# Four stacked blocks: cross-attention decoder, recurrent time mixing, bias-key attention, masked cross-attention

A Trainium2 kernel in Tile, and a series of changes to it. Each change is traced through the code, then its result is given.

The kernel keeps the activations of four groups of 512 tokens in SBUF, feature-major, and updates them in place through four layers. The tensor engine does the projections, the attention products and the sums inside `norm`; the scalar engine does the table functions, and the vector and GpSimd engines share the elementwise work. In layers 0, 1 and 3 each group is a generator, and `interleave` emits the instructions of at most two groups in turn, the next one starting at least `lag` steps after the one before. Weights pass through five slots of tag `w`, and matmul outputs go to four single banks of tag `b1` and two double banks of tag `b2`. All semaphores and slot waits come from tile dependencies: a tile takes a slot at its first write and gives it back after its last access.

## The inputs

The reference program's inputs, by name, type and shape:

~~~text
x: float32 [32, 64, 256]
ctx_2048: float32 [32, 64, 256]
mask_1x1xSxS2_fc1: float32 [1, 1, 64, 64]
mask_Bx1xSxS2_ff1: float32 [32, 1, 64, 64]
mask_BxS2_bf1: bool [32, 64]
L0_xattn_ln1_s: float32 [256]
L0_xattn_ln1_b: float32 [256]
L0_xattn_w_qkv: float32 [256, 768]
L0_xattn_b_qkv: float32 [768]
L0_xattn_w_ao: float32 [256, 256]
L0_xattn_b_ao: float32 [256]
L0_xattn_ln2_s: float32 [256]
L0_xattn_ln2_b: float32 [256]
L0_xattn_w_q: float32 [256, 256]
L0_xattn_b_q: float32 [256]
L0_xattn_w_kv: float32 [256, 512]
L0_xattn_b_kv: float32 [512]
L0_xattn_w_co: float32 [256, 256]
L0_xattn_b_co: float32 [256]
L0_xattn_ln3_s: float32 [256]
L0_xattn_ln3_b: float32 [256]
L0_xattn_w1: float32 [256, 1024]
L0_xattn_b1: float32 [1024]
L0_xattn_w2: float32 [1024, 256]
L0_xattn_b2: float32 [256]
L1_xattn_ln1_w: float32 [256]
L1_xattn_ln1_b: float32 [256]
L1_xattn_ln2_w: float32 [256]
L1_xattn_ln2_b: float32 [256]
L1_xattn_maa_x: float32 [256]
L1_xattn_maa_w1: float32 [256, 160]
L1_xattn_maa_w2: float32 [5, 32, 256]
L1_xattn_maa_stack: float32 [1, 5, 256]
L1_xattn_time_decay: float32 [256]
L1_xattn_td_w1: float32 [256, 64]
L1_xattn_td_w2: float32 [64, 256]
L1_xattn_u: float32 [32, 8, 1]
L1_xattn_Wr: float32 [256, 256]
L1_xattn_Wk: float32 [256, 256]
L1_xattn_Wv: float32 [256, 256]
L1_xattn_Wg: float32 [256, 256]
L1_xattn_Wo: float32 [256, 256]
L1_xattn_gn_w: float32 [256]
L1_xattn_gn_b: float32 [256]
L1_xattn_ffn_maa_k: float32 [256]
L1_xattn_ffn_maa_r: float32 [256]
L1_xattn_Wfk: float32 [256, 256]
L1_xattn_Wfr: float32 [256, 256]
L1_xattn_Wfv: float32 [256, 256]
L2_xattn_ln1_scale: float32 [256]
L2_xattn_ln1_offset: float32 [256]
L2_xattn_wq1: float32 [256, 2048]
L2_xattn_bq1: float32 [2048]
L2_xattn_wk1: float32 [256, 2048]
L2_xattn_bk1: float32 [2048]
L2_xattn_wv1: float32 [256, 2048]
L2_xattn_bv1: float32 [2048]
L2_xattn_wo1: float32 [2048, 256]
L2_xattn_bo1: float32 [256]
L2_xattn_bias_k1: float32 [1, 1, 16, 128]
L2_xattn_bias_v1: float32 [1, 1, 16, 128]
L2_xattn_ln2_scale: float32 [256]
L2_xattn_ln2_offset: float32 [256]
L2_xattn_wq2: float32 [256, 2048]
L2_xattn_bq2: float32 [2048]
L2_xattn_wk2: float32 [256, 2048]
L2_xattn_bk2: float32 [2048]
L2_xattn_wv2: float32 [256, 2048]
L2_xattn_bv2: float32 [2048]
L2_xattn_wo2: float32 [2048, 256]
L2_xattn_bo2: float32 [256]
L2_xattn_bias_k2: float32 [1, 1, 16, 128]
L2_xattn_bias_v2: float32 [1, 1, 16, 128]
L2_xattn_ln_mlp_scale: float32 [256]
L2_xattn_ln_mlp_offset: float32 [256]
L2_xattn_w_fc1: float32 [256, 1024]
L2_xattn_b_fc1: float32 [1024]
L2_xattn_w_fc2: float32 [1024, 256]
L2_xattn_b_fc2: float32 [256]
L3_xattn_ln1_w: float32 [256]
L3_xattn_ln1_b: float32 [256]
L3_xattn_q_w: float32 [256, 256]
L3_xattn_q_b: float32 [256]
L3_xattn_k_w: float32 [256, 256]
L3_xattn_k_b: float32 [256]
L3_xattn_v_w: float32 [256, 256]
L3_xattn_v_b: float32 [256]
L3_xattn_cproj_w: float32 [256, 256]
L3_xattn_cproj_b: float32 [256]
L3_xattn_ln2_w: float32 [256]
L3_xattn_ln2_b: float32 [256]
L3_xattn_fc_w: float32 [256, 1024]
L3_xattn_fc_b: float32 [1024]
L3_xattn_proj_w: float32 [1024, 256]
L3_xattn_proj_b: float32 [256]
~~~

## The kernel

This version passes the check below.

~~~python
import math
from contextlib import ExitStack
import concourse.bass as bass
import concourse.tile as tile
from concourse import mybir
from concourse._compat import with_exitstack
F32 = mybir.dt.float32
U8 = mybir.dt.uint8
AF = mybir.ActivationFunctionType
ALU = mybir.AluOpType
AX = mybir.AxisListType
P = 128
B, S, D = 32, 64, 256
NT = B * S
G = 4
GT = NT // G
GB = B // G
NC = D // P
EPS = 1e-05
FMAX = 3.4028234663852886e38
WSLOT = 2048
C_ID, C_ONES, C_HB, C_HB8, C_SEL, C_GAT, C_M0, C_M1 = 0, 128, 256, 384, 512, 1536, 2560, 2561
C_N = 2562
VECS = [
    ("L0_xattn_ln1_s", 2), ("L0_xattn_ln1_b", 2), ("L0_xattn_b_qkv", 6), ("L0_xattn_b_ao", 2),
    ("L0_xattn_ln2_s", 2), ("L0_xattn_ln2_b", 2), ("L0_xattn_b_q", 2), ("L0_xattn_b_kv", 4),
    ("L0_xattn_b_co", 2), ("L0_xattn_ln3_s", 2), ("L0_xattn_ln3_b", 2), ("L0_xattn_b1", 8),
    ("L0_xattn_b2", 2),
    ("L1_xattn_ln1_w", 2), ("L1_xattn_ln1_b", 2), ("L1_xattn_ln2_w", 2), ("L1_xattn_ln2_b", 2),
    ("L1_xattn_maa_x", 2), ("L1_xattn_maa_stack", 10), ("L1_xattn_time_decay", 2),
    ("L1_xattn_u", 2), ("L1_xattn_gn_w", 2), ("L1_xattn_gn_b", 2), ("L1_xattn_ffn_maa_k", 2),
    ("L1_xattn_ffn_maa_r", 2),
    ("L2_xattn_ln1_scale", 2), ("L2_xattn_ln1_offset", 2), ("L2_xattn_bq1", 16),
    ("L2_xattn_bk1", 16), ("L2_xattn_bo1", 2), ("L2_xattn_bias_k1", 16), ("L2_xattn_bias_v1", 16),
    ("L2_xattn_ln2_scale", 2), ("L2_xattn_ln2_offset", 2), ("L2_xattn_bq2", 16),
    ("L2_xattn_bk2", 16), ("L2_xattn_bo2", 2), ("L2_xattn_bias_k2", 16), ("L2_xattn_bias_v2", 16),
    ("L2_xattn_ln_mlp_scale", 2), ("L2_xattn_ln_mlp_offset", 2), ("L2_xattn_b_fc1", 8),
    ("L2_xattn_b_fc2", 2),
    ("L3_xattn_ln1_w", 2), ("L3_xattn_ln1_b", 2), ("L3_xattn_q_b", 2), ("L3_xattn_k_b", 2),
    ("L3_xattn_v_b", 2), ("L3_xattn_cproj_b", 2), ("L3_xattn_ln2_w", 2), ("L3_xattn_ln2_b", 2),
    ("L3_xattn_fc_b", 8), ("L3_xattn_proj_b", 2),
]
VAT, _n = {}, 0
for _name, _c in VECS:
    VAT[_name] = _n
    _n += _c
NV = _n
L0A, L0B, L0C, L0D, L1A, L1B, L1C, L2A = 0, 1, 2, 3, 4, 5, 6, 7
L2F1, L2F2, L3A, L3B, L3C, NSLOT = 23, 24, 25, 26, 27, 28
@with_exitstack
def kernel_body(
    ctx: ExitStack,
    tc: tile.TileContext,
    xT: bass.AP,
    cT: bass.AP,
    s0: bass.AP,
    m_self: bass.AP,
    m_cross: bass.AP,
    m_key: bass.AP,
    vecs: bass.AP,
    vrow: bass.AP,
    wts: bass.AP,
    cst: bass.AP,
    out: bass.AP,
    upto: int = 4,
):
    nc = tc.nc
    V, A, PL, PE = nc.vector, nc.scalar, nc.gpsimd, nc.tensor
    cp = ctx.enter_context(tc.tile_pool(name="cp", bufs=1))
    xp = ctx.enter_context(tc.tile_pool(name="xp", bufs=1))
    wp = ctx.enter_context(tc.tile_pool(name="wp", bufs=5))
    lp = ctx.enter_context(tc.tile_pool(name="lp", bufs=2))
    ps1 = ctx.enter_context(tc.tile_pool(name="ps1", bufs=4, space=bass.MemoryType.PSUM))
    ps2 = ctx.enter_context(tc.tile_pool(name="ps2", bufs=2, space=bass.MemoryType.PSUM))
    def bank(name):
        return ps1.tile([P, 512], F32, tag="b1", name=name)
    def banks(name):
        return ps2.tile([P, 2, 512], F32, tag="b2", name=name)
    ct = cp.tile([P, C_N], F32, name="ct")
    nc.sync.dma_start(ct[:, :C_SEL], cst[:, :C_SEL])
    nc.sync.dma_start(ct[:, C_SEL:], cst[:, C_SEL:])
    vt = cp.tile([P, NV], F32, name="vt")
    nc.sync.dma_start(vt, vecs)
    eps = cp.tile([P, 1], F32, name="eps")
    V.memset(eps, EPS)
    ident = ct[:, C_ID : C_ID + P]
    ones = ct[:, C_ONES : C_ONES + P]
    hb = ct[:, C_HB : C_HB + P]
    hb8 = ct[:, C_HB8 : C_HB8 + P]
    m0 = ct[:, C_M0 : C_M0 + 1]
    m1 = ct[:, C_M1 : C_M1 + 1]
    def vec(name, i=0):
        at = VAT[name] + i
        return vt[:, at : at + 1]
    xs, cs = [], []
    for g in range(G):
        xg = xp.tile([P, NC, GT], F32, name=f"x{g}")
        nc.sync.dma_start(xg, xT[:, g])
        xs.append(xg)
        if g == 0:
            w_first = wp.tile([P, WSLOT], F32, tag="w", name="w_first")
            nc.sync.dma_start(w_first, wts[L0A])
    for g in range(G):
        cg = xp.tile([P, NC, GT], F32, name=f"c{g}")
        nc.gpsimd.dma_start(cg, cT[:, g])
        cs.append(cg)
    def slot(i):
        if i == L0A:
            return w_first
        w = wp.tile([P, WSLOT], F32, tag="w", name=f"w{i}")
        nc.sync.dma_start(w, wts[i])
        return w
    def linear(ps, w, at, n, m, y, k=NC, cols=P):
        for kc in range(k):
            o = at + kc * n + m * P
            PE.matmul(ps, w[:, o : o + cols], y[:, kc, :], start=(kc == 0), stop=(kc == k - 1))
    def norm(xg, mat, wname, bname, pool, nm, shared=True, y=None):
        xc = pool.tile([P, NC, GT], F32, tag="n_xc", name=f"xc_{nm}")
        sq = pool.tile([P, NC, GT], F32, tag="n_sq", name=f"sq_{nm}")
        if y is None:
            y = pool.tile([P, NC, GT], F32, tag="n_y", name=f"y_{nm}")
        if shared:
            mp = bank(f"mp_{nm}")
            for c in range(NC):
                PE.matmul(mp, mat, xg[:, c, :], start=(c == 0), stop=(c == NC - 1))
            V.tensor_tensor(xc, xg, mp.unsqueeze(1).to_broadcast([P, NC, GT]), ALU.subtract)
            A.activation(sq, xc, AF.Square)
            vp = bank(f"vp_{nm}")
            for c in range(NC):
                PE.matmul(vp, mat, sq[:, c, :], start=(c == 0), stop=(c == NC - 1))
            rs = pool.tile([P, GT], F32, tag="n_rs", name=f"rs_{nm}")
            A.activation(rs, vp, AF.Sqrt, bias=eps)
            V.reciprocal(rs, rs)
            PL.tensor_tensor(y, xc, rs.unsqueeze(1).to_broadcast([P, NC, GT]), ALU.mult)
        else:
            mp = banks(f"mp_{nm}")
            for c in range(NC):
                PE.matmul(mp[:, c, :], mat, xg[:, c, :], start=True, stop=True)
            V.tensor_tensor(xc, xg, mp, ALU.subtract)
            A.activation(sq, xc, AF.Square)
            vp = banks(f"vp_{nm}")
            for c in range(NC):
                PE.matmul(vp[:, c, :], mat, sq[:, c, :], start=True, stop=True)
            A.activation(sq, vp, AF.Sqrt, bias=eps)
            V.reciprocal(sq, sq)
            PL.tensor_tensor(y, xc, sq, ALU.mult)
        for c in range(NC):
            V.tensor_scalar(y[:, c, :], y[:, c, :], vec(wname, c), vec(bname, c), ALU.mult, ALU.add)
        return y
    def softmax(s, src, n, keys, pool, nm, scale=1.0):
        mx = pool.tile([P, n], F32, tag="sm_mx", name=f"mx_{nm}")
        V.tensor_reduce(mx, src, AX.X, ALU.max)
        mb = mx
        if len(src.shape) == 4:
            mb = mx.rearrange("p (a b) -> p a b", a=src.shape[1])
        to = s
        if len(src.shape) == 4:
            to = s.rearrange("p (a b) k -> p a b k", a=src.shape[1])
        V.tensor_tensor(to, src, mb.unsqueeze(len(mb.shape)).to_broadcast(list(src.shape)), ALU.subtract)
        A.activation(s, s, AF.Exp, scale=scale)
        sm = pool.tile([P, n], F32, tag="sm_sum", name=f"sm_{nm}")
        V.tensor_reduce(sm, s, AX.X, ALU.add)
        V.reciprocal(sm, sm)
        return sm
    def interleave(parts, lag, most=2):
        parts, going, turn = list(parts), [], lag
        while parts or going:
            if parts and len(going) < most and (turn >= lag or not going):
                going.append(parts.pop(0))
                turn = 0
            turn += 1
            for p in list(going):
                if next(p, True):
                    going.remove(p)
    def transposed(p, pool, nm):
        tp = bank(f"tp_{nm}")
        for bp in range(4):
            PE.transpose(tp[:, bp * P : (bp + 1) * P], p[:, 2 * bp : 2 * bp + 2, :], ident)
        pt = pool.tile([P, 4, P], F32, tag="pt", name=f"pt_{nm}")
        A.copy(pt.rearrange("p a b -> p (a b)"), tp)
        return pt
    def attn16(g, yq, ykv, wq, wk, wv, bq, bk, bv, masked, pool, nm):
        qb = pool.tile([P, NC, GB, 2, S], F32, tag="qb", name=f"qb_{nm}")
        kT = pool.tile([P, NC, GT], F32, tag="kT", name=f"kT_{nm}")
        v = pool.tile([P, 4, D], F32, tag="v", name=f"v_{nm}")
        oT = pool.tile([P, NC, GT], F32, tag="oT", name=f"oT_{nm}")
        for c in range(NC):
            qp = bank(f"qp_{nm}_{c}")
            linear(qp, wq[0], wq[1], wq[2], wq[3] + c, yq)
            qv = qp.rearrange("p (b q) -> p b q", b=GB)
            V.tensor_scalar(qb[:, c, :, 0, :], qv, bq[c], m0, ALU.add, ALU.mult)
            V.tensor_scalar(qb[:, c, :, 1, :], qv, bq[c], m1, ALU.add, ALU.mult)
            kp = bank(f"kp_{nm}_{c}")
            linear(kp, wk[0], wk[1], wk[2], wk[3] + c, ykv)
            A.activation(kT[:, c, :], kp, AF.Identity, bias=bk[c])
            yield
        for h in range(2):
            vp = bank(f"vp_{nm}_{h}")
            for i in range(2):
                bp = 2 * h + i
                for kc in range(NC):
                    o = wv[1] + kc * wv[2] + wv[3] * P
                    PE.matmul(
                        vp[:, i * D : (i + 1) * D], ykv[:, kc, bp * P : (bp + 1) * P],
                        wv[0][:, o : o + D], start=(kc == 0), stop=(kc == NC - 1),
                    )
            A.copy(v[:, 2 * h : 2 * h + 2, :].rearrange("p a d -> p (a d)"), vp)
        yield
        def weights(pr):
            c, rows = pr // 4, slice(32 * (pr % 4), 32 * (pr % 4) + 32)
            sp = bank(f"sp_{nm}_{pr}")
            for b in range(GB):
                PE.matmul(
                    sp[:, b * S : (b + 1) * S], qb[rows, c, b, :, :],
                    kT[rows, c, b * S : (b + 1) * S], start=True, stop=True,
                )
            s = pool.tile([P, GB, S], F32, tag="s", name=f"s_{nm}_{pr}", bufs=6)
            masked(s, sp.rearrange("p (b k) -> p b k", b=GB))
            rc = softmax(s, s, GB, S, pool, f"{nm}_{pr}")
            PL.tensor_tensor(s, s, rc.unsqueeze(2).to_broadcast([P, GB, S]), ALU.mult)
            return s
        def gathered(pr, s, pv):
            rows = slice(32 * (pr % 4), 32 * (pr % 4) + 32)
            pt = transposed(s, pool, f"{nm}_{pr}")
            for b2 in range(2):
                half = slice(64 * b2, 64 * b2 + 64)
                for bp in range(4):
                    PE.matmul(
                        pv[rows, b2, bp * P : (bp + 1) * P], v[half, bp, 32 * pr : 32 * pr + 32],
                        pt[half, bp, :], start=True, stop=True,
                    )
        def own(c, pv):
            pvv = pv.rearrange("p a (b h q) -> p (a b) h q", h=2, q=S)
            t = pool.tile([P, GB, S], F32, tag="ot", name=f"ot_{nm}_{c}")
            V.tensor_scalar(t, pvv[:, :, 0, :], m0, bv[c], ALU.mult, ALU.add)
            ov = oT[:, c, :].rearrange("p (b a q) -> p b a q", a=2, q=S)
            for b2 in range(2):
                V.scalar_tensor_tensor(
                    ov[:, :, b2, :], pvv[:, 4 * b2 : 4 * b2 + 4, 1, :], m1,
                    t[:, 4 * b2 : 4 * b2 + 4, :], ALU.mult, ALU.add,
                )
        ahead = [weights(0), weights(1)]
        yield
        for pr in range(8):
            if pr + 2 < 8:
                ahead.append(weights(pr + 2))
            if pr % 4 == 0:
                pv = banks(f"pv_{nm}_{pr}")
            gathered(pr, ahead.pop(0), pv)
            if pr % 4 == 3:
                own(pr // 4, pv)
            yield
        return oT
    def add_linear(xg, w, at, n, y, k, bias, nm):
        for m in range(NC):
            ps = bank(f"al_{nm}_{m}")
            linear(ps, w, at, n, m, y, k)
            if bias is None:
                V.tensor_tensor(xg[:, m, :], ps, xg[:, m, :], ALU.add)
            else:
                V.scalar_tensor_tensor(xg[:, m, :], ps, bias[m], xg[:, m, :], ALU.add, ALU.add)
    def mlp(xg, y, w1, w2, b1, b2, func, pool, nm):
        h = pool.tile([P, 8, GT], F32, tag="hm", name=f"hm_{nm}", bufs=1)
        for m in range(8):
            ps = bank(f"h_{nm}_{m}")
            linear(ps, w1, 0, 1024, m, y)
            A.activation(h[:, m, :], ps, func, bias=vec(b1, m))
            if m % 2:
                yield
        add_linear(xg, w2, 0, D, h, 8, [vec(b2, 0), vec(b2, 1)], nm)
    def cols(name, at=0):
        return [vec(name, at), vec(name, at + 1)]
    with ExitStack() as st:
        kp0 = st.enter_context(tc.tile_pool(name="kp0", bufs=1))
        p0 = st.enter_context(tc.tile_pool(name="p0", bufs=2))
        ms = kp0.tile([P, S], F32, name="ms")
        mc = kp0.tile([P, B, S], F32, name="mc")
        for h in range(2):
            nc.scalar.dma_start(ms[64 * h : 64 * h + 64, :], m_self)
            nc.gpsimd.dma_start(mc[64 * h : 64 * h + 64, :, :], m_cross)
        ns = kp0.tile([P, S], F32, name="ns")
        V.tensor_scalar(ns, ms, 10000.0, -10000.0, ALU.mult, ALU.add)
        V.tensor_scalar_mul(ms, ms, 0.25)
        ncr = kp0.tile([P, B, S], F32, name="ncr")
        V.tensor_scalar(ncr, mc, 10000.0, -10000.0, ALU.mult, ALU.add)
        V.tensor_scalar_mul(mc, mc, 0.25)
        wa, wb, wc, wd = slot(L0A), slot(L0B), slot(L0C), slot(L0D)
        def layer0(g):
            xg = xs[g]
            def mask_self(s, sp):
                V.tensor_tensor(s, sp, ms.unsqueeze(1).to_broadcast([P, GB, S]), ALU.mult)
                PL.tensor_tensor(s, s, ns.unsqueeze(1).to_broadcast([P, GB, S]), ALU.add)
            def mask_cross(s, sp):
                V.tensor_tensor(s, sp, mc[:, g * GB : (g + 1) * GB, :], ALU.mult)
                PL.tensor_tensor(s, s, ncr[:, g * GB : (g + 1) * GB, :], ALU.add)
            y = norm(xg, ones, "L0_xattn_ln1_s", "L0_xattn_ln1_b", lp, f"a{g}")
            bn = "L0_xattn_b_qkv"
            o = yield from attn16(
                g, y, y, (wa, 0, 768, 0), (wa, 0, 768, 2), (wa, 0, 768, 4),
                cols(bn, 0), cols(bn, 2), cols(bn, 4), mask_self, p0, f"a{g}",
            )
            add_linear(xg, wa, 1536, D, o, NC, cols("L0_xattn_b_ao"), f"a{g}")
            yield
            y = norm(xg, ones, "L0_xattn_ln2_s", "L0_xattn_ln2_b", lp, f"b{g}")
            bn = "L0_xattn_b_kv"
            o = yield from attn16(
                g, y, cs[g], (wb, 0, D, 0), (wb, 512, 512, 0), (wb, 512, 512, 2),
                cols("L0_xattn_b_q"), cols(bn, 0), cols(bn, 2), mask_cross, p0, f"b{g}",
            )
            add_linear(xg, wb, 1536, D, o, NC, cols("L0_xattn_b_co"), f"b{g}")
            yield
            y = norm(xg, ones, "L0_xattn_ln3_s", "L0_xattn_ln3_b", lp, f"c{g}")
            yield from mlp(xg, y, wc, wd, "L0_xattn_b1", "L0_xattn_b2", AF.Gelu_apprx_tanh, p0, f"c{g}")
        interleave([layer0(g) for g in range(G)], 14)
    if upto < 2:
        for g in range(G):
            nc.sync.dma_start(out[:, g], xs[g])
        return
    def bt(ap):
        return ap.rearrange("p (b t) -> p b t", b=GB)
    def cbt(ap):
        return ap.rearrange("p c (b t) -> p (c b) t", b=GB)
    def shift(sx, xa, cg, t):
        sv, xv = cbt(sx), cbt(xa)
        PL.tensor_tensor(sv[:, :, 1:], xv[:, :, :-1], xv[:, :, 1:], ALU.subtract)
        PL.tensor_tensor(sv[:, :, 0:1], cbt(cg)[:, :, t : t + 1], xv[:, :, 0:1], ALU.subtract)
    with tc.tile_pool(name="k1", bufs=1) as k1, tc.tile_pool(name="p1", bufs=2) as p1:
        s0t = k1.tile([P, NC, 8, B], F32, name="s0t")
        nc.scalar.dma_start(s0t, s0)
        wa, wb, wc = slot(L1A), slot(L1B), slot(L1C)
        def layer1(g):
            xg, cg = xs[g], cs[g]
            def big(tag, bufs=2):
                return p1.tile([P, NC, GT], F32, tag=tag, name=f"{tag}_{g}", bufs=bufs)
            xa = norm(xg, ones, "L1_xattn_ln1_w", "L1_xattn_ln1_b", lp, f"d{g}")
            sx = big("sx")
            shift(sx, xa, cg, 1)
            xx = big("xm", 4)
            for c in range(NC):
                V.scalar_tensor_tensor(
                    xx[:, c, :], sx[:, c, :], vec("L1_xattn_maa_x", c), xa[:, c, :], ALU.mult, ALU.add
                )
            t5 = p1.tile([P, GT], F32, tag="t5", name=f"t5_{g}")
            t5b = p1.tile([32, GT], F32, tag="t5b", name=f"t5b_{g}")
            ps = bank(f"t5p_{g}")
            linear(ps, wa, 0, 160, 0, xx)
            A.activation(t5, ps, AF.Tanh)
            ps = bank(f"t5bp_{g}")
            linear(ps[:32, :], wa, 0, 160, 1, xx, cols=32)
            A.activation(t5b, ps[:32, :], AF.Tanh)
            def mixed(f):
                xm = p1.tile([P, NC, GT], F32, tag="xm", name=f"xm_{g}_{f}", bufs=4)
                for c in range(NC):
                    mp = bank(f"mp_{g}_{f}_{c}")
                    if f < 4:
                        rows = slice(32 * f, 32 * f + 32)
                        PE.matmul(mp, wa[rows, 448 + c * P : 448 + (c + 1) * P], t5[rows, :], start=True, stop=True)
                    else:
                        PE.matmul(mp, wa[:32, 704 + c * P : 704 + (c + 1) * P], t5b, start=True, stop=True)
                    V.scalar_tensor_tensor(
                        xm[:, c, :], mp, vec("L1_xattn_maa_stack", 2 * f + c), sx[:, c, :], ALU.add, ALU.mult
                    )
                PL.tensor_tensor(xm, xm, xa, ALU.add)
                return xm
            yield
            xw = mixed(1)
            dw = p1.tile([64, GT], F32, tag="dw", name=f"dw_{g}")
            ps = bank(f"dwp_{g}")
            linear(ps[:64, :], wa, 320, 64, 0, xw, cols=64)
            A.activation(dw, ps[:64, :], AF.Tanh)
            ws = big("ws")
            PL.memset(cbt(ws)[:, :, 0:1], 0.0)
            for c in range(NC):
                ps = bank(f"wp_{g}_{c}")
                PE.matmul(ps, wa[:64, 960 + c * P : 960 + (c + 1) * P], dw, start=True, stop=True)
                e = p1.tile([P, GT], F32, tag="e", name=f"e_{g}_{c}")
                A.activation(e, ps, AF.Exp, bias=vec("L1_xattn_time_decay", c))
                A.activation(bt(ws[:, c, :])[:, :, 1:], bt(e)[:, :, :-1], AF.Exp, scale=-1.0)
            k, v, r, gt = big("k"), big("v"), big("r"), big("gt")
            yield
            xk = mixed(0)
            for c in range(NC):
                ps = bank(f"kp1_{g}_{c}")
                linear(ps, wb, 0, D, c, xk)
                A.copy(k[:, c, :], ps)
            yield
            xv = mixed(2)
            for c in range(NC):
                ps = bank(f"vp1_{g}_{c}")
                linear(ps, wb, 512, D, c, xv)
                A.copy(v[:, c, :], ps)
            yield
            xr = mixed(3)
            for c in range(NC):
                ps = bank(f"rp1_{g}_{c}")
                linear(ps, wb, 1024, D, c, xr)
                A.copy(r[:, c, :], ps)
            yield
            xgt = mixed(4)
            for c in range(NC):
                ps = bank(f"gp1_{g}_{c}")
                linear(ps, wb, 1536, D, c, xgt)
                A.activation(gt[:, c, :], ps, AF.Silu)
            yield
            for c in range(NC):
                op = bank(f"op_{g}_{c}")
                for j in range(8):
                    vj = bank(f"vj_{g}_{c}_{j}")
                    PE.matmul(vj, ct[:, C_SEL + j * P : C_SEL + (j + 1) * P], v[:, c, :], start=True, stop=True)
                    a = p1.tile([P, GT], F32, tag="a", name=f"a_{g}_{c}_{j}", bufs=3)
                    PL.tensor_copy(bt(a)[:, :, 0:1], s0t[:, c, j, g * GB : (g + 1) * GB].unsqueeze(2))
                    V.tensor_tensor(
                        bt(a)[:, :, 1:], bt(vj)[:, :, :-1], bt(k[:, c, :])[:, :, :-1], ALU.mult
                    )
                    V.tensor_tensor_scan(a, ws[:, c, :], a, 0.0, ALU.mult, ALU.add)
                    PL.tensor_tensor(a, a, r[:, c, :], ALU.mult)
                    PE.matmul(op, ct[:, C_GAT + j * P : C_GAT + (j + 1) * P], a, start=(j == 0), stop=(j == 7))
                    yield
                ruk = p1.tile([P, GT], F32, tag="ruk", name=f"ruk_{g}_{c}")
                V.scalar_tensor_tensor(ruk, r[:, c, :], vec("L1_xattn_u", c), k[:, c, :], ALU.mult, ALU.mult)
                bp = bank(f"bp_{g}_{c}")
                PE.matmul(bp, hb, ruk, start=True, stop=True)
                V.tensor_tensor(v[:, c, :], bp, v[:, c, :], ALU.mult)
                V.tensor_tensor(v[:, c, :], op, v[:, c, :], ALU.add)
            og = norm(v, hb8, "L1_xattn_gn_w", "L1_xattn_gn_b", lp, f"gn{g}", shared=False)
            PL.tensor_tensor(og, og, gt, ALU.mult)
            add_linear(xg, wc, 0, D, og, NC, None, f"d{g}")
            yield
            xa = norm(xg, ones, "L1_xattn_ln2_w", "L1_xattn_ln2_b", lp, f"e{g}")
            sx = big("sx")
            shift(sx, xa, cg, 0)
            xk, xr = big("xm", 4), big("xm", 4)
            for c in range(NC):
                V.scalar_tensor_tensor(
                    xk[:, c, :], sx[:, c, :], vec("L1_xattn_ffn_maa_k", c), xa[:, c, :], ALU.mult, ALU.add
                )
                V.scalar_tensor_tensor(
                    xr[:, c, :], sx[:, c, :], vec("L1_xattn_ffn_maa_r", c), xa[:, c, :], ALU.mult, ALU.add
                )
            yield
            kk, rr = big("k"), big("r")
            for c in range(NC):
                ps = bank(f"kk_{g}_{c}")
                linear(ps, wc, 512, D, c, xk)
                A.activation(kk[:, c, :], ps, AF.Relu)
                ps = bank(f"rr_{g}_{c}")
                linear(ps, wc, 1024, D, c, xr)
                A.activation(rr[:, c, :], ps, AF.Sigmoid)
            PL.tensor_tensor(kk, kk, kk, ALU.mult)
            for c in range(NC):
                ps = bank(f"kv_{g}_{c}")
                linear(ps, wc, 1536, D, c, kk)
                V.tensor_tensor(rr[:, c, :], ps, rr[:, c, :], ALU.mult)
            PL.tensor_tensor(xg, xg, rr, ALU.add)
        interleave([layer1(g) for g in range(G)], 12)
    if upto < 3:
        for g in range(G):
            nc.sync.dma_start(out[:, g], xs[g])
        return
    def bias_attn(a, qd, g, h, wqk, wvo, vb, pool):
        nm = f"{a}{qd}{g}"
        v = pool.tile([P, 4, 512], F32, tag="v2", name=f"v2_{nm}")
        for bp in range(4):
            ps = bank(f"v2p_{nm}_{bp}")
            for kc in range(NC):
                PE.matmul(
                    ps, cs[g][:, kc, bp * P : (bp + 1) * P], wvo[:, 512 * kc : 512 * kc + 512],
                    start=(kc == 0), stop=(kc == NC - 1),
                )
            V.tensor_tensor(v[:, bp, :], ps, vb, ALU.add)
        o = pool.tile([P, 4, GT], F32, tag="o2", name=f"o2_{nm}")
        for pp in range(2):
            q = pool.tile([P, 2, GT], F32, tag="q2", name=f"q2_{nm}_{pp}")
            k = pool.tile([P, 2, GB, S + 1], F32, tag="k2", name=f"k2_{nm}_{pp}")
            for h2 in range(2):
                hd = 4 * qd + 2 * pp + h2
                ps = bank(f"q2p_{nm}_{pp}_{h2}")
                linear(ps, wqk, 0, 512, 2 * pp + h2, h)
                A.activation(q[:, h2, :], ps, AF.Identity, bias=vec(f"L2_xattn_bq{a}", hd))
                ps = bank(f"k2p_{nm}_{pp}_{h2}")
                linear(ps, wqk, 1024, 512, 2 * pp + h2, cs[g])
                V.tensor_scalar_add(k[:, h2, :, :S], bt(ps), vec(f"L2_xattn_bk{a}", hd))
                PL.tensor_copy(
                    k[:, h2, :, S : S + 1],
                    vec(f"L2_xattn_bias_k{a}", hd).unsqueeze(1).to_broadcast([P, GB, 1]),
                )
            sp = banks(f"s2p_{nm}_{pp}")
            for b in range(GB):
                for h2 in range(2):
                    PE.matmul(
                        sp[64 * h2 : 64 * h2 + 64, b // 4, (b % 4) * (S + 1) : (b % 4 + 1) * (S + 1)],
                        q[:, h2, b * S : (b + 1) * S], k[:, h2, b, :], start=True, stop=True,
                    )
            s = pool.tile([P, GB, S + 1], F32, tag="s2", name=f"s2_{nm}_{pp}")
            src = sp[:, :, : 4 * (S + 1)].rearrange("p a (b k) -> p a b k", k=S + 1)
            rc = softmax(s, src, GB, S + 1, pool, f"{nm}_{pp}", scale=1.0 / math.sqrt(128.0))
            pn = pool.tile([P, GB, S], F32, tag="pn", name=f"pn_{nm}_{pp}")
            PL.tensor_tensor(pn, s[:, :, :S], rc.unsqueeze(2).to_broadcast([P, GB, S]), ALU.mult)
            pt = transposed(pn, pool, f"{nm}_{pp}")
            pv = [bank(f"pv2_{nm}_{pp}_{b2}") for b2 in range(2)]
            for h2 in range(2):
                hc = slice((2 * pp + h2) * P, (2 * pp + h2 + 1) * P)
                for bp in range(4):
                    for b2 in range(2):
                        half = slice(64 * b2, 64 * b2 + 64)
                        at = h2 * 256 + bp * S
                        PE.matmul(
                            pv[b2][:, at : at + S], v[half, bp, hc], pt[half, bp, h2 * S : (h2 + 1) * S],
                            start=True, stop=True,
                        )
            for h2 in range(2):
                hd = 4 * qd + 2 * pp + h2
                ov = o[:, 2 * pp + h2, :].rearrange("p (b a q) -> p b a q", a=2, q=S)
                bv = vec(f"L2_xattn_bias_v{a}", hd)
                src = [t[:, h2 * 256 : h2 * 256 + 256].rearrange("p (b q) -> p b q", q=S) for t in pv]
                A.activation(ov[:, :, 0, :], src[0], AF.Identity, bias=bv)
                V.tensor_scalar_add(ov[:, :, 1, :], src[1], bv)
        bo = cols(f"L2_xattn_bo{a}") if qd == 0 else None
        add_linear(xs[g], wvo, 1024, D, o, 4, bo, f"o2{nm}")
    for a in (1, 2):
        with tc.tile_pool(name=f"k2{a}", bufs=1) as k2, tc.tile_pool(name=f"p2{a}", bufs=2) as p2:
            hs = []
            for g in range(G):
                h = k2.tile([P, NC, GT], F32, name=f"h{a}{g}")
                norm(xs[g], ones, f"L2_xattn_ln{a}_scale", f"L2_xattn_ln{a}_offset", lp, f"f{a}{g}", y=h)
                hs.append(h)
            for qd in range(4):
                wqk = slot(L2A + 8 * (a - 1) + 2 * qd)
                wvo = slot(L2A + 8 * (a - 1) + 2 * qd + 1)
                at = slice(512 * qd, 512 * qd + 512)
                vb = p2.tile([P, 512], F32, tag="vb", name=f"vb_{a}_{qd}")
                vs = p2.tile([P, 512], F32, tag="vs", name=f"vs_{a}_{qd}")
                nc.sync.dma_start(vb, vrow[a - 1, 0:1, at].to_broadcast([P, 512]))
                nc.sync.dma_start(vs, vrow[a - 1, 1:2, at].to_broadcast([P, 512]))
                PL.tensor_tensor(vb, vb, vs, ALU.subtract)
                for g in range(G):
                    bias_attn(a, qd, g, hs[g], wqk, wvo, vb, p2)
    with tc.tile_pool(name="p2m", bufs=2) as p2:
        wa, wb = slot(L2F1), slot(L2F2)
        for g in range(G):
            y = norm(xs[g], ones, "L2_xattn_ln_mlp_scale", "L2_xattn_ln_mlp_offset", lp, f"h{g}")
            for _ in mlp(xs[g], y, wa, wb, "L2_xattn_b_fc1", "L2_xattn_b_fc2", AF.Gelu, p2, f"h{g}"):
                pass
    if upto < 4:
        for g in range(G):
            nc.sync.dma_start(out[:, g], xs[g])
        return
    with tc.tile_pool(name="k3", bufs=1) as k3, tc.tile_pool(name="p3", bufs=2) as p3:
        mu = k3.tile([P, NT], U8, name="mu")
        nc.scalar.dma_start(mu, m_key.to_broadcast([P, NT]))
        mk = k3.tile([P, B, S], F32, name="mk")
        V.tensor_scalar(mk.rearrange("p b k -> p (b k)"), mu, 1.0, FMAX, ALU.subtract, ALU.mult)
        wa, wb, wc = slot(L3A), slot(L3B), slot(L3C)
        def layer3(g):
            xg = xs[g]
            def mask_keys(s, sp):
                V.scalar_tensor_tensor(s, sp, 0.25, mk[:, g * GB : (g + 1) * GB, :], ALU.mult, ALU.add)
            y = norm(xg, ones, "L3_xattn_ln1_w", "L3_xattn_ln1_b", lp, f"i{g}")
            o = yield from attn16(
                g, y, cs[g], (wa, 0, D, 0), (wa, 512, D, 0), (wa, 1024, D, 0),
                cols("L3_xattn_q_b"), cols("L3_xattn_k_b"), cols("L3_xattn_v_b"), mask_keys, p3, f"i{g}",
            )
            add_linear(xg, wa, 1536, D, o, NC, cols("L3_xattn_cproj_b"), f"i{g}")
            yield
            y = norm(xg, ones, "L3_xattn_ln2_w", "L3_xattn_ln2_b", lp, f"j{g}")
            yield from mlp(xg, y, wb, wc, "L3_xattn_fc_b", "L3_xattn_proj_b", AF.Gelu_apprx_tanh, p3, f"j{g}")
            nc.sync.dma_start(out[:, g], xg)
        interleave([layer3(g) for g in range(G)], 8)
def _constants():
    import numpy as np
    c = np.zeros((P, C_N), np.float32)
    i = np.arange(P)
    head = i // 8
    same = head[:, None] == head[None, :]
    c[:, C_ID : C_ID + P] = np.eye(P)
    c[:, C_ONES : C_ONES + P] = 1.0 / D
    c[:, C_HB : C_HB + P] = same
    c[:, C_HB8 : C_HB8 + P] = same / 8.0
    for j in range(8):
        sel = same & ((i % 8) == j)[:, None]
        c[:, C_SEL + j * P : C_SEL + (j + 1) * P] = sel
        c[:, C_GAT + j * P : C_GAT + (j + 1) * P] = sel.T
    c[:, C_M0] = (i // 16) % 2 == 0
    c[:, C_M1] = (i // 16) % 2 == 1
    return c
def _layout(inputs):
    import numpy as np
    f = {k: np.asarray(v) for k, v in inputs.items()}
    def rows(w):
        return w.reshape(-1, P, w.shape[1]).transpose(1, 0, 2).reshape(P, -1)
    def tall(w):
        return np.concatenate([w, np.zeros((P - w.shape[0], w.shape[1]), w.dtype)], 0)
    def slot(*parts):
        w = np.concatenate(parts, 1)
        return np.concatenate([w, np.zeros((P, WSLOT - w.shape[1]), w.dtype)], 1)
    l0 = {k[9:]: v for k, v in f.items() if k.startswith("L0_xattn_")}
    l1 = {k[9:]: v for k, v in f.items() if k.startswith("L1_xattn_")}
    l2 = {k[9:]: v for k, v in f.items() if k.startswith("L2_xattn_")}
    l3 = {k[9:]: v for k, v in f.items() if k.startswith("L3_xattn_")}
    w2 = l1["maa_w2"]
    slots = [
        slot(rows(l0["w_qkv"]), rows(l0["w_ao"])),
        slot(rows(l0["w_q"]), rows(l0["w_kv"]), rows(l0["w_co"])),
        slot(rows(l0["w1"])),
        slot(rows(l0["w2"])),
        slot(rows(l1["maa_w1"]), rows(l1["td_w1"]), w2[:4].reshape(P, D), tall(w2[4]), tall(l1["td_w2"])),
        slot(*(rows(l1[n].T) for n in ("Wk", "Wv", "Wr", "Wg"))),
        slot(*(rows(l1[n].T) for n in ("Wo", "Wfk", "Wfr", "Wfv"))),
    ]
    for a in "12":
        for q in range(4):
            at = slice(512 * q, 512 * q + 512)
            slots.append(slot(rows(l2["wq" + a][:, at]), rows(l2["wk" + a][:, at])))
            slots.append(slot(rows(l2["wv" + a][:, at]), rows(l2["wo" + a][at])))
    slots += [
        slot(rows(l2["w_fc1"])),
        slot(rows(l2["w_fc2"])),
        slot(*(rows(l3[n]) for n in ("q_w", "k_w", "v_w", "cproj_w"))),
        slot(rows(l3["fc_w"])),
        slot(rows(l3["proj_w"])),
    ]
    def feature_major(x):
        return x.reshape(G, GT, NC, P).transpose(3, 0, 2, 1)
    ctx = f["ctx_2048"]
    arrays = {
        "xT": feature_major(f["x"]),
        "cT": feature_major(ctx),
        "s0": ctx[:, 2:10].reshape(B, NC, P, 8).transpose(2, 1, 3, 0),
        "m_self": f["mask_1x1xSxS2_fc1"].reshape(S, S),
        "m_cross": f["mask_Bx1xSxS2_ff1"].reshape(B, S, S).transpose(1, 0, 2),
        "m_key": np.ascontiguousarray(f["mask_BxS2_bf1"]).view(np.uint8).reshape(1, NT),
        "vecs": np.concatenate([f[n].reshape(-1, P).T for n, _ in VECS], 1),
        "vrow": np.stack([np.stack([l2[f"b{v}"].reshape(-1), l2[f"bias_v{a}"].reshape(-1)]) for a, v in (("1", "v1"), ("2", "v2"))]),
        "wts": np.stack(slots),
        "cst": _constants(),
    }
    return {k: np.ascontiguousarray(v) for k, v in arrays.items()}
def build(arrays, upto=4):
    import concourse.bacc as bacc
    nc = bacc.Bacc("TRN2", target_bir_lowering=False, num_devices=1)
    args = [
        nc.dram_tensor(f"in_{n}", a.shape, mybir.dt.from_np(a.dtype), kind="ExternalInput").ap()
        for n, a in arrays.items()
    ]
    args.append(nc.dram_tensor("out_0", (P, G, NC, GT), F32, kind="ExternalOutput").ap())
    with tile.TileContext(nc) as tc:
        kernel_body(tc, *args, upto=upto)
    return nc
def kernel(**inputs):
    from concourse.bass_utils import run_bass_kernel_spmd
    arrays = _layout(inputs)
    nc = build(arrays)
    r = run_bass_kernel_spmd(nc, [{f"in_{n}": a for n, a in arrays.items()}], core_ids=[0])
    got = r.results[0]["out_0"]
    return got.transpose(1, 3, 2, 0).reshape(B, S, D)
~~~

## The check

Each version is built for the chip and then run in the instruction-level simulator with its race detector on. The run must end, and the outputs must be finite and agree with the reference within bounds. A version can fail by a data race (a PSUM bank conflict among them), a semaphore race, a deadlock, NaN or inf, wrong values, a read of memory that it has not written, or a refusal by the build. The simulator fills memory that was never written with NaN and refuses most reads of bytes that still belong to an earlier tile. Tile gives a tile its slot at its first write; tiles of one tag take their slots in the order in which the code first writes them, while other ready work may be reordered; a deadlock over slots is found when the kernel is built.

## Change 1, to the kernel above

~~~diff
--- before.py
+++ after.py
@@ -373,7 +373,7 @@
             for c in range(NC):
                 ps = bank(f"wp_{g}_{c}")
                 PE.matmul(ps, wa[:64, 960 + c * P : 960 + (c + 1) * P], dw, start=True, stop=True)
-                e = p1.tile([P, GT], F32, tag="e", name=f"e_{g}_{c}")
+                e = p1.tile([P, GT], F32, tag="e", name=f"e_{g}_{c}", bufs=1)
                 A.activation(e, ps, AF.Exp, bias=vec("L1_xattn_time_decay", c))
                 A.activation(bt(ws[:, c, :])[:, :, 1:], bt(e)[:, :, :-1], AF.Exp, scale=-1.0)
             k, v, r, gt = big("k"), big("v"), big("r"), big("gt")
~~~

The change gives the tag `e`, the intermediate of the decay computation in `layer1`, one slot instead of the pool's two. Two things are to be checked: whether the second `A.activation` has read `e` into `ws` before the next `c` or group writes that slot, and whether a wait for that slot leaves the `b1` banks able to move on.

In one trip `A.activation(e, ps, AF.Exp, bias=...)` writes `e`, and the next line, which writes `ws[:, c, :]`, is its only reader. No `yield` stands between them, so the other group cannot put a write of `e` there. A slot is released only after all accessors of its tile, so the next `e` waits for that read. The tag `e` occurs on this one line, so its count is 1 everywhere.

While `wp_g_1` waits for the slot it keeps a `b1` bank. The slot is freed by the activation into `ws`, and `ws` already has its slot from the `PL.memset` above the loop. `ws` has two slots, and `most=2` admits a third group only after one has ended, with all its scans earlier in the code.

At this step the other group holds, in code order, one `op` across its `yield`. With both `wp` tiles that makes three of four banks, and what frees `e` needs no further bank. The wait ends.

Verdict: it passes the check.

Result: the version passed the check.

## Change 2, to the kernel above

~~~diff
--- before.py
+++ after.py
@@ -324,24 +324,24 @@
         sv, xv = cbt(sx), cbt(xa)
         PL.tensor_tensor(sv[:, :, 1:], xv[:, :, :-1], xv[:, :, 1:], ALU.subtract)
         PL.tensor_tensor(sv[:, :, 0:1], cbt(cg)[:, :, t : t + 1], xv[:, :, 0:1], ALU.subtract)
-    with tc.tile_pool(name="k1", bufs=1) as k1, tc.tile_pool(name="p1", bufs=2) as p1:
+    with tc.tile_pool(name="k1", bufs=1) as k1, tc.tile_pool(name="p1", bufs=1) as p1:
         s0t = k1.tile([P, NC, 8, B], F32, name="s0t")
         nc.scalar.dma_start(s0t, s0)
         wa, wb, wc = slot(L1A), slot(L1B), slot(L1C)
         def layer1(g):
             xg, cg = xs[g], cs[g]
-            def big(tag, bufs=2):
+            def big(tag, bufs=1):
                 return p1.tile([P, NC, GT], F32, tag=tag, name=f"{tag}_{g}", bufs=bufs)
             xa = norm(xg, ones, "L1_xattn_ln1_w", "L1_xattn_ln1_b", lp, f"d{g}")
-            sx = big("sx")
+            sx = big("sx", 2)
             shift(sx, xa, cg, 1)
-            xx = big("xm", 4)
+            xx = big("xm", 3)
             for c in range(NC):
                 V.scalar_tensor_tensor(
                     xx[:, c, :], sx[:, c, :], vec("L1_xattn_maa_x", c), xa[:, c, :], ALU.mult, ALU.add
                 )
-            t5 = p1.tile([P, GT], F32, tag="t5", name=f"t5_{g}")
-            t5b = p1.tile([32, GT], F32, tag="t5b", name=f"t5b_{g}")
+            t5 = p1.tile([P, GT], F32, tag="t5", name=f"t5_{g}", bufs=2)
+            t5b = p1.tile([32, GT], F32, tag="t5b", name=f"t5b_{g}", bufs=2)
             ps = bank(f"t5p_{g}")
             linear(ps, wa, 0, 160, 0, xx)
             A.activation(t5, ps, AF.Tanh)
@@ -349,7 +349,7 @@
             linear(ps[:32, :], wa, 0, 160, 1, xx, cols=32)
             A.activation(t5b, ps[:32, :], AF.Tanh)
             def mixed(f):
-                xm = p1.tile([P, NC, GT], F32, tag="xm", name=f"xm_{g}_{f}", bufs=4)
+                xm = p1.tile([P, NC, GT], F32, tag="xm", name=f"xm_{g}_{f}", bufs=3)
                 for c in range(NC):
                     mp = bank(f"mp_{g}_{f}_{c}")
                     if f < 4:
@@ -402,6 +402,7 @@
                 linear(ps, wb, 1536, D, c, xgt)
                 A.activation(gt[:, c, :], ps, AF.Silu)
             yield
+            yo = big("yo")
             for c in range(NC):
                 op = bank(f"op_{g}_{c}")
                 for j in range(8):
@@ -416,7 +417,7 @@
                     PL.tensor_tensor(a, a, r[:, c, :], ALU.mult)
                     PE.matmul(op, ct[:, C_GAT + j * P : C_GAT + (j + 1) * P], a, start=(j == 0), stop=(j == 7))
                     yield
-                ruk = p1.tile([P, GT], F32, tag="ruk", name=f"ruk_{g}_{c}")
+                ruk = p1.tile([P, GT], F32, tag="ruk", name=f"ruk_{g}_{c}", bufs=2)
                 V.scalar_tensor_tensor(ruk, r[:, c, :], vec("L1_xattn_u", c), k[:, c, :], ALU.mult, ALU.mult)
                 bp = bank(f"bp_{g}_{c}")
                 PE.matmul(bp, hb, ruk, start=True, stop=True)
~~~

The change cuts `p1` and the default of `big` to one slot, sets explicit counts for `sx`, `xm`, `t5`, `t5b` and `ruk`, and allocates `yo`, while the scan output still goes to `v`. Two things are to be checked: whether `yo` needs no write or read to be legal, and whether one slot each for `k`, `v`, `r`, `gt` and `ws` lets both interleaved groups finish.

`yo = big("yo")` is followed by no write and no read: both sums still go to `v[:, c, :]`, and `norm` takes `v`. A tile gets its slot at its first write, so `yo` takes none and nothing unwritten is read. This place holds.

Group 1's `PL.memset` of `ws` stands in the code before group 0's `c` = 1 scans, which read the only `ws` slot. `wp_1_1`, `kp1_1_0`, `kp1_1_1` and `op_0_1` would keep all four `b1` banks from `vj_0_1_1`. That is a fault, but slots are dealt out on leaving the `TileContext`, after the body has been traced.

Tracing stops earlier. `sx = big("sx", 2)` asks two slots for tag `sx`. After its 23rd `yield`, group 0 calls `sx = big("sx")`, whose default is now 1. Tiles of one tag in a pool share one set of `bufs` slots, so 2 and 1 contradict and the build refuses the call. `big("xm", 4)` against `bufs=3` conflicts likewise, two lines further down.

Verdict: the build refuses it.

Result: the version was refused by the build.

~~~text
AssertionError: In a pool, same tags must have the same bufs, align_bytes and offset, but bufs 1 != 2 or align_bytes 32 != 32 or offset None != None for sx
  line 456, in kernel_body: interleave([layer1(g) for g in range(G)], 12)
  line 173, in interleave: if next(p, True):
  line 431, in layer1: sx = big("sx")
  line 334, in big: return p1.tile([P, NC, GT], F32, tag=tag, name=f"{tag}_{g}", bufs=bufs)
~~~

## Change 3, to the kernel above

~~~diff
--- before.py
+++ after.py
@@ -324,7 +324,7 @@
         sv, xv = cbt(sx), cbt(xa)
         PL.tensor_tensor(sv[:, :, 1:], xv[:, :, :-1], xv[:, :, 1:], ALU.subtract)
         PL.tensor_tensor(sv[:, :, 0:1], cbt(cg)[:, :, t : t + 1], xv[:, :, 0:1], ALU.subtract)
-    with tc.tile_pool(name="k1", bufs=1) as k1, tc.tile_pool(name="p1", bufs=2) as p1:
+    with tc.tile_pool(name="k1", bufs=1) as k1, tc.tile_pool(name="p1", bufs=1) as p1:
         s0t = k1.tile([P, NC, 8, B], F32, name="s0t")
         nc.scalar.dma_start(s0t, s0)
         wa, wb, wc = slot(L1A), slot(L1B), slot(L1C)
~~~

The change lowers the default of pool `p1` from two slots to one, which reaches the tags without their own count: `t5`, `t5b`, `dw`, `e` and `ruk`. Two things are to be checked: whether the last `mixed` calls of one group read `t5` and `t5b` before the next group must write them, and whether waits for `dw`, `e` and `ruk` never form a cycle with the `b1` banks.

`t5` is written in a group's step 1 and last read by `mixed(3)` in step 5; `t5b` is read only by `mixed(4)` in step 6. With a lag of 12, group 1 writes them after group 0's step 13. A group ends in step 25 and `most=2`, so groups 2 and 3 start in rounds 26 and 38, where the group still running has just done step 14 and step 13. Every last read stands earlier in the code than the write that reuses the slot.

`dw` is written and read by both `wp` matmuls inside step 2. `e` is read on the line after its write, and `ruk` by `PE.matmul(bp, hb, ruk, start=True, stop=True)` two lines below its own. No `yield` separates them, so each wait points back to earlier code.

Banks of `b1` are also taken in code order. At `ruk` at most two `op` tiles and `bp` make three of four; around `dw` and `e`, at most one `op` and two `wp` tiles make three. No wait points forward, so no cycle forms.

Verdict: it passes the check.

Result: the version passed the check.
